# Gated linear attention plus parallel feed-forward layer with layer norms

A Trainium2 kernel in raw Bass, and a series of changes to it. Each change is traced through the code, then its result is given.

The two sequences of 1024 tokens are cut into four groups of 512 tokens, and each call `main(g, ffn, rec)` runs the attention recurrence of group `g` beside the feed-forward part and output of group `g - 1`, so there is a first call without feed-forward, a loop over groups 1 to 3, and a last call without recurrence. The sync engine loads `x`, weights and residual tiles and stores outputs; the tensor engine transposes and multiplies into the PSUM banks `acc`, `two` and `gla`. The scalar engine evacuates banks and applies activations, the vector engine does statistics, decays, state updates, weight quantisation and the final combine, and the GpSimd engine does layer-norm scalars, low halves and the residual add. Each engine has its own instruction stream, and cumulative counts on named semaphores are what order one engine's accesses after another's.

## The inputs

The reference program's inputs, by name, type and shape:

~~~text
L0_attn_x: float32 [2, 1024, 512]
L0_attn_Wq: float32 [512, 512]
L0_attn_Wk: float32 [512, 512]
L0_attn_Wv: float32 [512, 512]
L0_attn_Wg: float32 [512, 512]
L0_attn_Wo: float32 [512, 512]
L0_attn_gamma: float32 [512]
L0_attn_beta: float32 [512]
L0_ffn_up_kernel: float32 [512, 2048]
L0_ffn_up_bias: float32 [2048]
L0_ffn_down_kernel: float32 [2048, 512]
L0_ffn_down_bias: float32 [512]
~~~

## The kernel

This version passes the check below.

~~~python
from contextlib import ExitStack
import numpy as np
import concourse.bass as bass
from concourse import mybir
from concourse.alu_op_type import AluOpType as ALU
F32 = mybir.dt.float32
F16 = mybir.dt.float16
BF16 = mybir.dt.bfloat16
I32 = mybir.dt.int32
U16 = mybir.dt.uint16
U8 = mybir.dt.uint8
ACT = mybir.ActivationFunctionType
AX = mybir.AxisListType
P = 128
B, L, D, H = 2, 1024, 512, 16
HD = D // H
F = 4 * D
DT, FT = D // P, F // P
HPT = P // HD
C = 32
TB = 256
TG = B * TB
G = L // TB
NT = TG // P
NCH, CB = TG // C, TB // C
EPS = 1e-5
WS = 1024.0
LEAST = 2.0 ** -28
QB = 32
QW = 1024
EXPONENT = 0x7F800000
MAIN = [("F", 0), ("W", 0), ("F", 1), ("F", 2), ("F", 3), ("A", 0), ("U", 0), ("F", 4), ("A", 1), ("U", 1),
        ("F", 5), ("C", 1), ("X", 0), ("F", 6), ("F", 7), ("A", 2), ("U", 2), ("F", 8), ("F", 9), ("A", 3),
        ("U", 3), ("F", 10), ("S", 0), ("F", 11), ("F", 12), ("F", 13), ("F", 14), ("F", 15), ("F", 16),
        ("Y", 0), ("Y", 1), ("Y", 2), ("Y", 3)]
FFN_ITEMS = ("F", "W")
BANK_TURN = [("Ad", 0), ("Al", 0), ("U", 0), ("Ad", 1), ("Al", 1), ("U", 1), ("Ad", 2), ("Al", 2), ("U", 2),
             ("Ad", 3), ("Al", 3), ("U", 3), ("Y", 0), ("Y", 1), ("Y", 2), ("Y", 3)]
FIRST = 0
DVE_STEPS = 67
def first(g):
    return isinstance(g, int) and g == FIRST
class Tally:
    def __init__(self, sem):
        self.sem, self.base, self.n = sem, 0, 0
    def at(self, base):
        self.base, self.n = base, 0
    def mark(self, instruction):
        self.n += 1
        instruction.then_inc(self.sem, 1)
    def now(self):
        return self.base + self.n
def layer_kernel(nc, x, Wq, Wk, Wv, Wg, Wo, gamma, beta, w_up, b_up, w_dn, b_dn, ident, masks, out):
    with ExitStack() as ctx:
        def sb(name, shape, dt):
            return ctx.enter_context(nc.sbuf_tensor(name, shape, dt))
        def sem(name):
            return ctx.enter_context(nc.semaphore(name))
        wT = sb("wT", [P, 4, 2, DT, D], F16)
        woT = sb("woT", [P, 2, DT, D], F16)
        wup = sb("wup", [P, DT, F], BF16)
        wdn = sb("wdn", [P, FT, D], BF16)
        bup = sb("bup", [P, FT], F32)
        gam = sb("gam", [P, DT], F32)
        bet = sb("bet", [P, DT], F32)
        row = sb("row", [P, D], F32)
        idf = sb("idf", [P, P], F32)
        idh = sb("idh", [P, P], F16)
        msk = sb("msk", [P, 64], U8)
        half = sb("half", [P, NT], F32)
        eps = sb("eps", [P, NT], F32)
        nat = sb("nat", [P, NT, D], F32)
        hl = sb("hl", [P, NT, 2, D], F16)
        st = sb("st", [P, NT, 6], F32)
        mv = sb("mv", [P, NT, 2], F32)
        ve = sb("ve", [P, NT], F32)
        rstd = sb("rstd", [P, NT], F32)
        xr = sb("xr", [P, 2, D], F32)
        xnT = sb("xnT", [P, 2, DT, TG], F16)
        xpT = sb("xpT", [P, 2, DT, TG], F16)
        ynT = sb("ynT", [P, 2, DT, TG], F16)
        q = sb("q", [P, DT, TG], F32)
        k = sb("k", [P, DT, TG], F32)
        pre = sb("pre", [P, DT, TG], F32)
        V = sb("V", [P, DT, TG], F32)
        A = sb("A", [P, DT, NCH, C], F32)
        S = sb("S", [P, DT, B, CB + 1, HD], F32)
        Stmp = sb("Stmp", [P, DT, B, HD], F32)
        suf = sb("suf", [P, 2 * TG], F32)
        Qd = sb("Qd", [P, 2, TG], F32)
        Kd = sb("Kd", [P, 2, TG], F32)
        Q8 = sb("Q8", [P, 2, TG // 2], F32)
        K8 = sb("K8", [P, 2, TG], F32)
        Q16 = sb("Q16", [P, 2, TG // 2], F32)
        K16 = sb("K16", [P, 2, TG], F32)
        KT = sb("KT", [P, 2, TG], F32)
        hid = sb("hid", [P, 2, TG], F32)
        hh = sb("hh", [P, 2, 2, TG], F16)
        qst = ynT[:, 0, :, :].rearrange("p a b -> p (a b)").bitcast(F32)
        qx = ynT[:, 1, :, :].rearrange("p a b -> p (a b)").bitcast(F32)
        qu = hid[:, :, :].rearrange("p a b -> p (a b)")
        q0 = hh[:, 0, :, :].rearrange("p a b -> p (a b)").bitcast(BF16)
        q1 = hh[:, 1, :, :].rearrange("p a b -> p (a b)").bitcast(BF16)
        q2 = xr[:, 0, :].bitcast(BF16)
        qb = xr[:, 1, :]
        acc = [ctx.enter_context(nc.psum_tensor(f"acc{j}", [P, D], F32)) for j in range(4)]
        two = [ctx.enter_context(nc.psum_tensor(f"two{j}", [P, D], F32)) for j in range(2)]
        gla = [ctx.enter_context(nc.psum_tensor(f"gla{j}", [P, D], F32)) for j in range(2)]
        proj_bank = [two[0], two[1], gla[0], gla[1]]
        x_in = sem("x_in")
        w_in = [sem(f"w_in{m}") for m in range(5)]
        c_in = sem("c_in")
        q_in = sem("q_in")
        res_in = [sem(f"res_in{i}") for i in range(2)]
        out_done = [sem(f"out_done{i}") for i in range(2)]
        xp_copied = sem("xp_copied")
        dve_step = sem("dve_step")
        w_T = sem("w_T")
        w_hi = sem("w_hi")
        w_lo = sem("w_lo")
        wo_copy = sem("wo_copy")
        row_mm = sem("row_mm")
        row_ok = sem("row_ok")
        c_ready = sem("c_ready")
        p_ready = sem("p_ready")
        q_ready = sem("q_ready")
        q_read = sem("q_read")
        ln_stat = sem("ln_stat")
        ln_ve = sem("ln_ve")
        ln_rstd = sem("ln_rstd")
        ln_norm = sem("ln_norm")
        ln_hi = sem("ln_hi")
        ln_lo = sem("ln_lo")
        hl_T = sem("hl_T")
        hl_out = sem("hl_out")
        y_T = sem("y_T")
        proj = sem("proj")
        proj_out = sem("proj_out")
        v_out = sem("v_out")
        carry = sem("carry")
        qk_d = sem("qk_d")
        qk_l = sem("qk_l")
        qk_c = sem("qk_c")
        k_T = sem("k_T")
        a_d = sem("a_d")
        a_l = sem("a_l")
        a_d_out = sem("a_d_out")
        a_l_out = sem("a_l_out")
        u_mm = sem("u_mm")
        u_out = sem("u_out")
        s_ok = sem("s_ok")
        y_mm = sem("y_mm")
        y_out = sem("y_out")
        up_mm = sem("up_mm")
        h_f = sem("h_f")
        h_hi = sem("h_hi")
        h_lo = sem("h_lo")
        dn_mm = sem("dn_mm")
        acc_ok = sem("acc_ok")
        res_ok = sem("res_ok")
        comb = sem("comb")
        x_g = x.rearrange("b (g j p) d -> p b g j d", g=G, p=P)
        out_g = out.rearrange("b (g j p) d -> p b g j d", g=G, p=P)
        up_v = w_up.rearrange("(t p) (s n) -> t s p n", p=P, n=QW)
        dn_v = w_dn.rearrange("(s u p) n -> s p u n", p=P, u=QW // D)
        SLICES = [("up", t, s) for t in range(DT) for s in range(F // QW)] + [("dn", 0, s) for s in range(FT * D // QW)]
        def tile_of(dram, g, j):
            return dram[:, j // (NT // B), bass.ds(g, 1), j % (NT // B), :].rearrange("p a d -> p (a d)")
        def ln_index(kind, g):
            if kind == "y":
                return 2 * g + 2
            return 2 * g - 1
        def transposed_index(n):
            return n - 1 if isinstance(n, int) and n == 2 * G else n
        def bank_of(kind, dt):
            return gla[BANK_TURN.index((kind, dt)) % 2]
        def wait_apart(engine, *waits):
            waits = [(s, n if isinstance(n, int) else engine.to_reg(n)) for s, n in waits]
            engine.wait_ge(c_in, 96)
            for s, n in waits:
                engine.wait_ge(s, n)
        block = ctx.enter_context(nc.Block())
        @block.sync
        def _(sp):
            def load_x(g):
                for b in range(B):
                    sp.dma_start(nat[:, b * 2:b * 2 + 2, :],
                                 x_g[:, b, bass.ds(g, 1), :, :].rearrange("p a j d -> p (a j) d")).then_inc(x_in, 16)
            stages = [pre, k, q, V, A]
            load_x(0)
            sp.dma_start(idf[:], ident).then_inc(c_in, 16)
            sp.dma_start(Q8[:, 0, 0:64], masks).then_inc(c_in, 16)
            sp.dma_start(gam[:], gamma.rearrange("(t p) -> p t", p=P), allow_slow_non_contiguous=True).then_inc(c_in, 16)
            sp.dma_start(bet[:], beta.rearrange("(t p) -> p t", p=P), allow_slow_non_contiguous=True).then_inc(c_in, 16)
            sp.dma_start(bup[:], b_up.rearrange("(t p) -> p t", p=P), allow_slow_non_contiguous=True).then_inc(c_in, 16)
            sp.dma_start(row[:], b_dn.rearrange("(a d) -> a d", a=1).to_broadcast([P, D])).then_inc(c_in, 16)
            for m, w in enumerate((Wg, Wk, Wq, Wv, Wo)):
                dst = stages[m][:] if m < 4 else A[:].rearrange("p a b c -> p a (b c)")
                sp.dma_start(dst, w.rearrange("(t p) n -> p t n", p=P)).then_inc(w_in[m], 16)
            for n, (kind, t, s) in enumerate(SLICES):
                if n:
                    sp.wait_ge(q_read, n)
                src, dst = (up_v[t, s], qst) if kind == "up" else (dn_v[s], qst.rearrange("p (u n) -> p u n", n=D))
                sp.dma_start(dst, src).then_inc(q_in, 16)
                if n == 1:
                    sp.wait_ge(ln_lo, 4)
                    load_x(1)
            sp.wait_ge(hl_out, 4)
            sp.dma_start(xpT[:], xnT[:]).then_inc(xp_copied, 16)
            def outputs(g, more):
                for j in range(NT):
                    sp.wait_ge(comb, 4 * (g - 1) + j + 1)
                    sp.dma_start(tile_of(out_g, g - 1, j), xr[:, j % 2, :]).then_inc(out_done[j % 2], 16)
                    if j < 2:
                        sp.wait_ge(out_done[j], 32 * (g - 1) + 16)
                        sp.dma_start(xr[:, j, :], tile_of(x_g, g - 1, j + 2)).then_inc(res_in[j], 16)
                for j in range(2):
                    sp.wait_ge(out_done[j], 32 * g)
                    if more:
                        sp.dma_start(xr[:, j, :], tile_of(x_g, g, j)).then_inc(res_in[j], 16)
            sp.wait_ge(q_ready, len(SLICES))
            for j in range(2):
                sp.dma_start(xr[:, j, :], tile_of(x_g, 0, j)).then_inc(res_in[j], 16)
            with sp.Fori(1, G) as g:
                sp.wait_ge(ln_lo, 4 * (2 * g + 1))
                load_x((g + 1) % G)
                sp.wait_ge(up_mm, 16 * g)
                sp.dma_start(xpT[:], xnT[:]).then_inc(xp_copied, 16)
                outputs(g, True)
            outputs(G, False)
        @block.gpsimd
        def _(pool):
            nc.gpsimd.memset(eps[:], EPS).then_inc(p_ready, 1)
            nc.gpsimd.memset(half[:], -0.5).then_inc(p_ready, 1)
            def layer_norm(n):
                pool.wait_ge(ln_stat, 4 * n + 4)
                nc.gpsimd.tensor_tensor(ve[:], mv[:, :, 1], eps[:], ALU.add).then_inc(ln_ve, 1)
                pool.wait_ge(ln_ve, n + 1)
                nc.gpsimd.tensor_tensor(rstd[:], ve[:], half[:], ALU.pow).then_inc(ln_rstd, 1)
                for j in range(NT):
                    pool.wait_ge(ln_hi, 4 * n + j + 1)
                    nc.gpsimd.tensor_tensor(hl[:, j, 1, :], nat[:, j, :], hl[:, j, 0, :], ALU.subtract).then_inc(ln_lo, 1)
            def residual(g, j):
                pool.wait_ge(res_in[j % 2], 32 * (g - 1) + 16 * (j // 2) + 16)
                nc.gpsimd.tensor_tensor(xr[:, j % 2, :], xr[:, j % 2, :], row[:], ALU.add).then_inc(res_ok, 1)
            def main(g, ffn, rec):
                if ffn:
                    layer_norm(ln_index("y", g - 1))
                    for j in range(2):
                        residual(g, j)
                for kind, i in MAIN:
                    if kind == "F" and ffn and i < FT:
                        n = FT * (g - 1) + i
                        pool.wait_ge(h_hi, n + 1)
                        if i >= 2:
                            pool.wait_ge(dn_mm, (FT - 1) * (g - 1) + i - 1)
                        nc.gpsimd.tensor_tensor(hh[:, i % 2, 1, :], hid[:, i % 2, :], hh[:, i % 2, 0, :],
                                                ALU.subtract).then_inc(h_lo, 1)
                    if kind == "X" and rec:
                        layer_norm(ln_index("x", g + 1))
                if ffn:
                    for j in range(2, NT):
                        residual(g, j)
            pool.wait_ge(p_ready, 2)
            layer_norm(0)
            pool.wait_ge(row_ok, 1)
            main(FIRST, False, True)
            with pool.Fori(1, G) as g:
                main(g, True, True)
            main(G, True, False)
        @block.scalar
        def _(act):
            def transposed(n, dst, j):
                act.wait_ge(hl_T, 4 * transposed_index(n) + j + 1)
                src = two[j % 2][:].bitcast(F16).rearrange("p (h t c) -> p h t c", h=2, t=DT)
                nc.scalar.activation(dst[:, :, :, j * P:(j + 1) * P], src, ACT.Copy).then_inc(hl_out, 1)
            def main(g, ffn, rec):
                if rec:
                    if not first(g):
                        act.wait_ge(xp_copied, 16 * g)
                    for j in range(NT):
                        transposed(0 if first(g) else ln_index("x", g), xnT, j)
                    if ffn:
                        act.wait_ge(y_T, 4 * g)
                    for dt in range(DT):
                        n = 16 * g + 4 * dt
                        act.wait_ge(proj, n + 1)
                        nc.scalar.activation(pre[:, dt, :], proj_bank[0][:], ACT.Sigmoid, scale=1.0 / WS).then_inc(proj_out, 1)
                        act.wait_ge(proj, n + 2)
                        nc.scalar.activation(k[:, dt, :], proj_bank[1][:], ACT.Copy, scale=1.0 / WS).then_inc(proj_out, 1)
                        act.wait_ge(proj, n + 3)
                        nc.scalar.activation(q[:, dt, :], proj_bank[2][:], ACT.Copy,
                                             scale=HD ** -0.5 / WS / WS).then_inc(proj_out, 1)
                if ffn:
                    for j in range(NT):
                        transposed(ln_index("y", g - 1), ynT, j)
                for kind, i in MAIN:
                    if kind == "F" and ffn and i < FT:
                        n = FT * (g - 1) + i
                        act.wait_ge(up_mm, n + 1)
                        if i >= 2:
                            act.wait_ge(h_lo, n - 1)
                        nc.scalar.activation(hid[:, i % 2, :], two[i % 2][:], ACT.Gelu_apprx_tanh,
                                             bias=bup[:, i:i + 1]).then_inc(h_f, 1)
                        act.wait_ge(h_f, n + 1)
                        if i >= 2:
                            act.wait_ge(dn_mm, (FT - 1) * (g - 1) + i - 1)
                        nc.scalar.activation(hh[:, i % 2, 0, :], hid[:, i % 2, :], ACT.Copy).then_inc(h_hi, 1)
                    if kind == "U" and rec:
                        act.wait_ge(u_mm, 4 * g + i + 1)
                        if ffn and i == 0:
                            act.wait_ge(carry, g)
                        nc.scalar.activation(S[:, i, :, 1:, :],
                                             bank_of("U", i)[:].rearrange("p (b c v) -> p b c v", b=B, c=CB),
                                             ACT.Copy).then_inc(u_out, 1)
                    if kind == "Y" and rec:
                        act.wait_ge(y_mm, 4 * g + i + 1)
                        nc.scalar.activation(pre[:, i, :], bank_of("Y", i)[:], ACT.Copy).then_inc(y_out, 1)
            act.wait_ge(c_ready, 1)
            for m in range(5):
                for t in range(DT):
                    n = DT * m + t
                    act.wait_ge(w_T, n + 1)
                    bank = proj_bank[n % 4]
                    if m == 4:
                        if t >= 2:
                            act.wait_ge(row_mm, t - 1)
                        nc.scalar.activation(Kd[:, :, :].rearrange("p a b -> p (a b)")[:, (t % 2) * D:(t % 2 + 1) * D],
                                             bank[:], ACT.Copy).then_inc(wo_copy, 1)
                        nc.scalar.activation(woT[:, 0, t, :], bank[:], ACT.Identity,
                                             scale=gam[:, t:t + 1]).then_inc(w_hi, 1)
                    else:
                        nc.scalar.activation(wT[:, m, 0, t, :], bank[:], ACT.Copy, scale=WS).then_inc(w_hi, 1)
            main(FIRST, False, True)
            with act.Fori(1, G) as g:
                main(g, True, True)
            main(G, True, False)
        @block.vector
        def _(dve):
            chain = Tally(dve_step)
            def link(instruction):
                chain.mark(instruction)
                dve.wait_ge(dve_step, chain.now())
            def statistics(n, src, ready, count):
                for j in range(NT):
                    dve.wait_ge(ready, count(j))
                    chain.mark(nc.vector.bn_stats(st[:, j, :], src(j)))
                    wait_apart(dve, (dve_step, chain.now()))
                    nc.vector.bn_aggr(mv[:, j, :], st[:, j, :]).then_inc(ln_stat, 1)
            def normalise(n, src):
                dve.wait_ge(ln_rstd, n + 1)
                for j in range(NT):
                    nc.vector.tensor_scalar(nat[:, j, :], src(j), mv[:, j, 0:1], rstd[:, j:j + 1],
                                            ALU.subtract, ALU.mult).then_inc(ln_norm, 1)
                for j in range(NT):
                    dve.wait_ge(ln_norm, 4 * n + j + 1)
                    nc.vector.tensor_copy(hl[:, j, 0, :], nat[:, j, :]).then_inc(ln_hi, 1)
            def v_transposed(g, dt):
                dve.wait_ge(proj, 16 * g + 4 * dt + 4)
                nc.vector.transpose(V[:, dt, :], proj_bank[3][:]).then_inc(v_out, 1)
            def of(t, hf):
                return t[:, 2 * hf:2 * hf + 2, :].rearrange("p a b -> p (a b)")
            def blocks(ap, c):
                return ap.rearrange("p (n c) -> p n c", c=c)
            def double(hf, c):
                p, s = blocks(of(pre, hf), 2 * c), blocks(suf[:], 2 * c)
                n = 2 * TG // (2 * c)
                link(nc.vector.tensor_tensor(s[:, :, 0:c], s[:, :, 0:c],
                                             p[:, :, 2 * c - 1:2 * c].to_broadcast([P, n, c]), ALU.mult))
                link(nc.vector.tensor_tensor(p[:, :, c:2 * c], p[:, :, c:2 * c],
                                             p[:, :, c - 1:c].to_broadcast([P, n, c]), ALU.mult))
            def decays(g, hf):
                dve.wait_ge(proj_out, 12 * g + 6 * hf + 6)
                a = of(pre, hf)
                link(nc.vector.tensor_scalar(a, a, LEAST, None, ALU.max))
                pairs, s2 = blocks(a, 2), blocks(suf[:], 2)
                chain.mark(nc.vector.memset(s2[:, :, 1:2], 1.0))
                link(nc.vector.tensor_copy(s2[:, :, 0:1], pairs[:, :, 1:2]))
                link(nc.vector.tensor_tensor(pairs[:, :, 1:2], pairs[:, :, 1:2], pairs[:, :, 0:1], ALU.mult))
                double(hf, 2)
            def in_block(g, hf):
                if hf:
                    dve.wait_ge(a_d, 4 * g + 2)
                p, s = blocks(of(pre, hf), 8), blocks(suf[:], 8)
                qv, kv = blocks(of(q, hf), 8), blocks(of(k, hf), 8)
                qd, kd = (blocks(t[:].rearrange("p a b -> p (a b)"), 8) for t in (Qd, Kd))
                chain.mark(nc.vector.reciprocal(qd[:, :, 0:4], s[:, :, 0:4]))
                chain.mark(nc.vector.reciprocal(kd[:, :, 4:8], p[:, :, 4:8]))
                chain.mark(nc.vector.tensor_tensor(qd[:, :, 4:8], qv[:, :, 4:8], p[:, :, 4:8], ALU.mult))
                link(nc.vector.tensor_tensor(kd[:, :, 0:4], kv[:, :, 0:4], s[:, :, 0:4], ALU.mult))
                chain.mark(nc.vector.tensor_tensor(qd[:, :, 0:4], qd[:, :, 0:4], qv[:, :, 0:4], ALU.mult))
                nc.vector.tensor_tensor(kd[:, :, 4:8], kd[:, :, 4:8], kv[:, :, 4:8], ALU.mult).then_inc(qk_d, 1)
            def level(g, hf, c, Ql, Kl):
                if hf and c == 8:
                    dve.wait_ge(a_l, 4 * g + 2)
                n = 2 * TG // (2 * c)
                p, s = blocks(of(pre, hf), 2 * c), blocks(suf[:], 2 * c)
                qv, kv = blocks(of(q, hf), 2 * c), blocks(of(k, hf), 2 * c)
                ql = Ql[:].rearrange("p a (n c) -> p (a n) c", c=c)
                kl = blocks(Kl[:].rearrange("p a b -> p (a b)"), 2 * c)
                chain.mark(nc.vector.tensor_tensor(ql, qv[:, :, c:2 * c], p[:, :, c:2 * c], ALU.mult))
                nc.vector.tensor_tensor(kl[:, :, 0:c], kv[:, :, 0:c], s[:, :, 0:c], ALU.mult).then_inc(qk_l, 1)
            def whole_chunk(g, hf):
                chain.mark(nc.vector.tensor_tensor(of(q, hf), of(q, hf), of(pre, hf), ALU.mult))
                nc.vector.tensor_tensor(of(k, hf), of(k, hf), suf[:], ALU.mult).then_inc(qk_c, 1)
                dve.wait_ge(qk_c, 2 * g + hf + 1)
                if hf:
                    dve.wait_ge(u_mm, 4 * g + 2)
                nc.vector.transpose(KT[:].rearrange("p a b -> p (a b)"), of(k, hf)).then_inc(k_T, 1)
            def rest_of_chain(g, hf):
                double(hf, 4)
                level(g, hf, 8, Q8, K8)
                double(hf, 8)
                level(g, hf, 16, Q16, K16)
                double(hf, 16)
                whole_chunk(g, hf)
            def spread(m, lo, dims):
                return m[:, None, lo:lo + dims]
            def weights_out(g, dt):
                wait_apart(dve, (a_d, 4 * g + dt + 1))
                nc.vector.copy_predicated(A[:, dt, :, :], msk[:, 0:32].unsqueeze(1).to_broadcast([P, NCH, C]),
                                          bank_of("Ad", dt)[:].rearrange("p (c t) -> p c t", t=C)).then_inc(a_d_out, 1)
                wait_apart(dve, (a_l, 4 * g + dt + 1), (a_d_out, 4 * g + dt + 1))
                src = bank_of("Al", dt)
                to = A[:, dt, :, :].rearrange("p c (h u e) -> p c h u e", h=2, u=2)[:, :, :, 1, :]
                chain.mark(nc.vector.copy_predicated(
                    to, msk[:, 32:48].rearrange("p (h e) -> p h e", h=2).unsqueeze(1).to_broadcast([P, NCH, 2, 8]),
                    src[:, 0:TG // 2].rearrange("p (c h e) -> p c h e", h=2, e=8)))
                wait_apart(dve, (dve_step, chain.now()))
                nc.vector.copy_predicated(A[:, dt, :, 16:32], msk[:, 48:64].unsqueeze(1).to_broadcast([P, NCH, 16]),
                                          src[:, TG // 2:TG].rearrange("p (c t) -> p c t", t=16)).then_inc(a_l_out, 1)
            def states(g):
                dve.wait_ge(u_out, 4 * g + 4)
                dec = pre[:].rearrange("p a (b c t) -> p a b c t", b=B, c=CB)
                for c in range(CB):
                    d = dec[:, :, :, c, C - 1:C].to_broadcast([P, DT, B, HD])
                    link(nc.vector.tensor_tensor(Stmp[:], S[:, :, :, c, :], d, ALU.mult))
                    add = nc.vector.tensor_tensor(S[:, :, :, c + 1, :], S[:, :, :, c + 1, :], Stmp[:], ALU.add)
                    if c < CB - 1:
                        link(add)
                    else:
                        add.then_inc(s_ok, 1)
            def combine(g, j):
                dve.wait_ge(acc_ok, 4 * (g - 1) + j + 1)
                dve.wait_ge(res_ok, 4 * (g - 1) + j + 1)
                nc.vector.scalar_tensor_tensor(xr[:, j % 2, :], acc[j][:], 1.0 / WS, xr[:, j % 2, :],
                                               ALU.mult, ALU.add).then_inc(comb, 1)
            def quantise(n):
                kind, t, s = SLICES[n]
                dve.wait_ge(q_in, 16 * (n + 1))
                nb = QW // QB
                blk = qx.rearrange("p (n b) -> p n b", b=QB)
                amax, inv, scl = qb[:, 0:nb], qb[:, nb:2 * nb], qb[:, 2 * nb:3 * nb]
                nc.vector.transpose(qx, qst).then_inc(q_read, 1)
                dve.wait_ge(q_read, n + 1)
                link(nc.vector.tensor_reduce(amax, blk, AX.X, ALU.max, apply_absolute_value=True))
                link(nc.vector.tensor_scalar(amax, amax, 1e-30, None, ALU.max))
                e = amax.bitcast(I32)
                link(nc.vector.tensor_scalar(e, e, EXPONENT, None, ALU.bitwise_and))
                chain.mark(nc.vector.tensor_scalar(inv.bitcast(I32), e, -1.0, float(257 << 23), ALU.mult, ALU.add))
                up = 0 if kind == "up" else 10
                link(nc.vector.tensor_scalar(scl.bitcast(I32), e, float((up - 3) << 23), None, ALU.add))
                link(nc.vector.tensor_tensor(blk, blk, inv.unsqueeze(2).to_broadcast([P, nb, QB]), ALU.mult))
                link(nc.vector.tensor_scalar(qu.bitcast(I32), qx.bitcast(I32), 0x7FFFFFFF, None, ALU.bitwise_and))
                chain.mark(nc.vector.tensor_scalar(q0, qu, 0.5, None, ALU.is_ge))
                link(nc.vector.tensor_scalar(q1, qu, 1.5, None, ALU.is_ge))
                link(nc.vector.tensor_scalar(qu, qu, 2.0, 12.0, ALU.max, ALU.min))
                chain.mark(nc.vector.tensor_tensor(q0, q0, q1, ALU.add))
                high = qu.bitcast(U16).rearrange("p (n two) -> p n two", two=2)[:, :, 1]
                r = q2.bitcast(U16)
                link(nc.vector.tensor_scalar(r, high, 32.0, None, ALU.add))
                link(nc.vector.tensor_scalar(r, r, 0xFFC0, None, ALU.bitwise_and))
                link(nc.vector.tensor_tensor(q0, q0, q2, ALU.add))
                link(nc.vector.scalar_tensor_tensor(q0.rearrange("p (n b) -> p n b", b=QB),
                                                    q0.rearrange("p (n b) -> p n b", b=QB), -2.0,
                                                    scl.unsqueeze(2).to_broadcast([P, nb, QB]), ALU.add, ALU.mult))
                sign = qx.bitcast(U16).rearrange("p (n two) -> p n two", two=2)[:, :, 1]
                link(nc.vector.scalar_tensor_tensor(q0.bitcast(U16), sign, 0x8000, q0.bitcast(U16),
                                                    ALU.bitwise_and, ALU.bitwise_or))
                dst = (wup[:, t, s * QW:(s + 1) * QW] if kind == "up" else
                       wdn[:, s * (QW // D):(s + 1) * (QW // D), :].rearrange("p a b -> p (a b)"))
                nc.vector.transpose(dst, q0).then_inc(q_ready, 1)
                dve.wait_ge(q_ready, n + 1)
            def main(g, ffn, rec, slices=()):
                slices = list(slices)
                def some(n):
                    for _ in range(n):
                        if slices:
                            quantise(slices.pop(0))
                y_src = lambda j: acc[j][:]
                if ffn:
                    n = ln_index("y", g - 1)
                    statistics(n, y_src, y_T, lambda j: 4 * (g - 1) + j + 1)
                    dve.wait_ge(hl_T, 4 * transposed_index(n))
                    normalise(n, y_src)
                if rec:
                    if ffn:
                        nc.vector.tensor_copy(S[:, :, :, 0, :], S[:, :, :, CB, :]).then_inc(carry, 1)
                    v_transposed(g, 0)
                    v_transposed(g, 1)
                    decays(g, 0)
                    v_transposed(g, 2)
                    in_block(g, 0)
                    v_transposed(g, 3)
                    rest_of_chain(g, 0)
                for kind, i in MAIN:
                    if not rec and kind not in FFN_ITEMS:
                        continue
                    if kind == "C":
                        decays(g, 1)
                        in_block(g, 1)
                        rest_of_chain(g, 1)
                        some(1)
                    if kind == "X":
                        n = ln_index("x", g + 1)
                        statistics(n, lambda j: nat[:, j, :], x_in, lambda j: 32 * (g + 2))
                        dve.wait_ge(hl_T, 4 * transposed_index(n))
                        normalise(n, lambda j: nat[:, j, :])
                    if kind == "A":
                        some(1)
                        weights_out(g, i)
                    if kind == "S":
                        some(2)
                        states(g)
                    if kind == "F" and i == FT and ffn:
                        for j in range(NT):
                            combine(g, j)
                some(len(slices))
            dve.wait_ge(c_in, 96)
            chain.mark(nc.vector.tensor_copy(idh[:], idf[:]))
            chain.mark(nc.vector.tensor_copy(msk[:], Q8[:, 0, 0:64]))
            chain.mark(nc.vector.memset(K8[:], 0.0))
            chain.mark(nc.vector.memset(K16[:], 0.0))
            chain.mark(nc.vector.memset(S[:, :, :, 0, :], 0.0))
            link(nc.vector.tensor_copy(Qd[:].rearrange("p a b -> p (a b)")[:, 0:DT * P].rearrange("p (t c) -> p t c", c=P),
                                       bet[:].unsqueeze(2).to_broadcast([P, DT, P])))
            nc.vector.tensor_scalar(gam[:], gam[:], WS, None, ALU.mult).then_inc(c_ready, 1)
            statistics(0, lambda j: nat[:, j, :], x_in, lambda j: 32)
            normalise(0, lambda j: nat[:, j, :])
            dve.wait_ge(c_ready, 1)
            for m in range(5):
                for t in range(DT):
                    dve.wait_ge(w_hi, DT * m + t + 1)
                    bank = proj_bank[(DT * m + t) % 4]
                    dst, hi, s = ((woT[:, 1, t, :], woT[:, 0, t, :], gam[:, t:t + 1]) if m == 4 else
                                  (wT[:, m, 1, t, :], wT[:, m, 0, t, :], WS))
                    nc.vector.scalar_tensor_tensor(dst, bank[:], s, hi, ALU.mult, ALU.subtract).then_inc(w_lo, 1)
            dve.wait_ge(row_mm, DT)
            nc.vector.tensor_tensor(row[:], row[:], acc[0][:], ALU.add).then_inc(row_ok, 1)
            dve.wait_ge(w_T, 5 * DT)
            link(nc.vector.memset(A[:], 0.0))
            main(FIRST, False, True, range(len(SLICES)))
            before = chain.now()
            with dve.Fori(1, G) as g:
                chain.at(before + (g - 1) * DVE_STEPS)
                main(g, True, True)
                assert chain.n == DVE_STEPS, chain.n
            chain.at(before + (G - 1) * DVE_STEPS)
            main(G, True, False)
        @block.tensor
        def _(pe):
            def halves_T(n, j):
                pe.wait_ge(ln_lo, 4 * n + j + 1)
                if j >= 2:
                    pe.wait_ge(hl_out, 4 * transposed_index(n) + j - 1)
                bank = two[j % 2][:].bitcast(F16).rearrange("p (h t c) -> p h t c", h=2, t=DT)
                for h in range(2):
                    for t in range(DT):
                        last = nc.tensor.transpose(bank[:, h, t, :], hl[:, j, h, t * P:(t + 1) * P], idh[:])
                last.then_inc(hl_T, 1)
            def project(g, dt):
                for m in range(4):
                    if dt and m < 3:
                        pe.wait_ge(proj_out, 12 * g + 3 * (dt - 1) + m + 1)
                    if dt and m == 3:
                        pe.wait_ge(v_out, 4 * g + dt)
                    for t in range(DT):
                        w = wT[:, m, :, t, dt * P:(dt + 1) * P]
                        for a, b in ((0, 0), (0, 1), (1, 0)):
                            last = nc.tensor.matmul(proj_bank[m][:], w[:, a, :], xnT[:, b, t, :],
                                                    start=(t == 0 and (a, b) == (0, 0)), stop=(t == DT - 1 and a == 1))
                    last.then_inc(proj, 1)
            def up(g, f):
                n = FT * (g - 1) + f
                if f >= 2:
                    pe.wait_ge(h_f, n - 1)
                for t in range(DT):
                    for b in range(2):
                        last = nc.tensor.matmul(two[f % 2][:], wup[:, t, f * P:(f + 1) * P], xpT[:, b, t, :],
                                                start=(t == 0 and b == 0), stop=(t == DT - 1 and b == 1))
                last.then_inc(up_mm, 1)
            def down(g, f):
                pe.wait_ge(h_lo, FT * (g - 1) + f + 1)
                for j in range(NT):
                    for b in range(2):
                        last = nc.tensor.matmul(acc[j][:], hh[:, f % 2, b, j * P:(j + 1) * P], wdn[:, f, :],
                                                start=False, stop=(f == FT - 1 and b == 1))
                    if f == FT - 1:
                        last.then_inc(acc_ok, 1)
                if f < FT - 1:
                    last.then_inc(dn_mm, 1)
            def output_projection(g):
                for j in range(NT):
                    for t in range(DT):
                        for a, b in ((0, 0), (0, 1), (1, 0)):
                            nc.tensor.matmul(acc[j][:], ynT[:, a, t, j * P:(j + 1) * P], woT[:, b, t, :],
                                             start=(t == 0 and (a, b) == (0, 0)), stop=False)
            def turn(g, kind, dt):
                n = BANK_TURN.index((kind, dt))
                if n < 2:
                    return []
                k2, d2 = BANK_TURN[n - 2]
                return [({"Ad": a_d_out, "Al": a_l_out, "U": u_out, "Y": y_out}[k2], 4 * g + d2 + 1)]
            def tiles(dst, lhsT, rhs, start=True, stop=True):
                for i in range(HPT):
                    r = slice(HD * i, HD * (i + 1))
                    last = nc.tensor.matmul(dst[r], lhsT[r], rhs[r], start=start, stop=stop)
                return last
            def weights(g, dt):
                l = dt % 2
                wait_apart(pe, *turn(g, "Ad", dt), (qk_d, 2 * g + dt // 2 + 1))
                bank = bank_of("Ad", dt)
                for c in range(NCH):
                    r = slice(C * c, C * (c + 1))
                    last = tiles(bank[:, r], Kd[:, l, r], Qd[:, l, r])
                last.then_inc(a_d, 1)
                wait_apart(pe, *turn(g, "Al", dt), (qk_l, 4 * g + 2 * (dt // 2) + 2))
                bank = bank_of("Al", dt)
                for c in range(NCH):
                    r, h = slice(C * c, C * (c + 1)), slice(16 * c, 16 * (c + 1))
                    tiles(bank[:, h], K8[:, l, r], Q8[:, l, h])
                    last = tiles(bank[:, TG // 2 + 16 * c:TG // 2 + 16 * (c + 1)], K16[:, l, r], Q16[:, l, h])
                last.then_inc(a_l, 1)
            def chunk_states(g, dt):
                wait_apart(pe, *turn(g, "U", dt), (k_T, 2 * g + dt // 2 + 1), (v_out, 4 * g + dt + 1))
                for c in range(NCH):
                    r = slice(C * c, C * (c + 1))
                    last = tiles(bank_of("U", dt)[:, r], KT[:, dt % 2, r], V[:, dt, r])
                last.then_inc(u_mm, 1)
            def outputs(g, dt):
                wait_apart(pe, *turn(g, "Y", dt), (a_l_out, 4 * g + dt + 1), (s_ok, g + 1))
                for c in range(NCH):
                    r = slice(C * c, C * (c + 1))
                    tiles(bank_of("Y", dt)[:, r], V[:, dt, r], A[:, dt, c, :], True, False)
                    last = tiles(bank_of("Y", dt)[:, r], S[:, dt, c // CB, c % CB, :], q[:, dt, r], False, True)
                last.then_inc(y_mm, 1)
            def main(g, ffn, rec):
                if rec:
                    for j in range(NT):
                        halves_T(0 if first(g) else ln_index("x", g), j)
                if ffn:
                    for j in range(NT):
                        pe.wait_ge(y_out, 4 * g)
                        for t in range(DT):
                            last = nc.tensor.transpose(acc[j][:, t * P:(t + 1) * P], pre[:, t, j * P:(j + 1) * P], idf[:])
                        last.then_inc(y_T, 1)
                if rec:
                    pe.wait_ge(hl_out, (4 if first(g) else 4 * ln_index("x", g) + 4))
                    for dt in range(DT):
                        project(g, dt)
                    pe.wait_ge(proj_out, 12 * g + 12)
                    pe.wait_ge(v_out, 4 * g + 4)
                if ffn:
                    n = ln_index("y", g - 1)
                    for j in range(NT):
                        halves_T(n, j)
                for kind, i in MAIN:
                    if kind == "F" and ffn:
                        if i == 0:
                            pe.wait_ge(hl_out, 4 * transposed_index(ln_index("y", g - 1)) + 4)
                            pe.wait_ge(xp_copied, 16 * g)
                            pe.wait_ge(q_ready, len(SLICES))
                        if i < FT:
                            up(g, i)
                        if i:
                            down(g, i - 1)
                    if kind == "W" and ffn:
                        output_projection(g)
                    if kind == "A" and rec:
                        weights(g, i)
                    if kind == "U" and rec:
                        chunk_states(g, i)
                    if kind == "Y" and rec:
                        outputs(g, i)
                if ffn and rec:
                    pe.wait_ge(comb, 4 * g)
            pe.wait_ge(c_in, 96)
            for m in range(5):
                pe.wait_ge(w_in[m], 16)
                stage = (pre, k, q, V, A)[m]
                for t in range(DT):
                    n = DT * m + t
                    if n >= 4:
                        pe.wait_ge(w_lo, n - 3)
                    bank = proj_bank[n % 4]
                    for o in range(DT):
                        src = stage[:, o, t * P:(t + 1) * P] if m < 4 else stage[:, o, :, :].rearrange("p a b -> p (a b)")[:, t * P:(t + 1) * P]
                        last = nc.tensor.transpose(bank[:, o * P:(o + 1) * P], src, idf[:])
                    last.then_inc(w_T, 1)
                    if m == 4:
                        pe.wait_ge(wo_copy, t + 1)
                        mm = nc.tensor.matmul(acc[0][:], Qd[:].rearrange("p a b -> p (a b)")[:, t * P:(t + 1) * P],
                                              Kd[:].rearrange("p a b -> p (a b)")[:, (t % 2) * D:(t % 2 + 1) * D],
                                              start=(t == 0), stop=(t == DT - 1))
                        mm.then_inc(row_mm, 1)
            pe.wait_ge(w_lo, 5 * DT)
            main(FIRST, False, True)
            with pe.Fori(1, G) as g:
                main(g, True, True)
            main(G, True, False)
_INS = ["L0_attn_x", "L0_attn_Wq", "L0_attn_Wk", "L0_attn_Wv", "L0_attn_Wg", "L0_attn_Wo", "L0_attn_gamma",
        "L0_attn_beta", "L0_ffn_up_kernel", "L0_ffn_up_bias", "L0_ffn_down_kernel", "L0_ffn_down_bias"]
def constants():
    s = np.arange(P)[:, None] % C
    t, u = np.arange(C)[None, :], np.arange(16)[None, :]
    in_block = (s // 8 == t // 8) & (s <= t)
    t8 = 16 * (u // 8) + 8 + u % 8
    level8 = (s // 16 == t8 // 16) & (s % 16 < 8)
    level16 = (s < 16) & (u >= 0)
    return np.eye(P, dtype=np.float32), np.concatenate([in_block, level8, level16], axis=1).astype(np.float32)
def kernel(**inputs):
    import numpy as _np
    import concourse.bacc as _bacc
    from concourse import mybir as _mybir
    from concourse.bass_utils import run_bass_kernel_spmd as _run
    nc = _bacc.Bacc("TRN2", target_bir_lowering=False, num_devices=1)
    arrays, args = {}, []
    ident, masks = constants()
    named = [(name, _np.ascontiguousarray(inputs[name])) for name in _INS] + [("ident", ident), ("masks", masks)]
    for name, a in named:
        arrays[f"in_{name}_dram"] = a
        args.append(nc.dram_tensor(f"in_{name}_dram", a.shape, _mybir.dt.from_np(a.dtype), kind="ExternalInput").ap())
    out = nc.dram_tensor("out_0_dram", (B, L, D), _mybir.dt.float32, kind="ExternalOutput").ap()
    layer_kernel(nc, *args, out)
    r = _run(nc, [arrays], core_ids=[0])
    return r.results[0]["out_0_dram"]
~~~

## The check

Each version is built for the chip and then run in the instruction-level simulator with its race detector on. The run must end, and the outputs must be finite and agree with the reference within bounds. A version can fail by a data race (a PSUM bank conflict among them), a semaphore race, a deadlock, NaN or inf, wrong values, a read of memory that it has not written, or a refusal by the build. The simulator fills memory that was never written with NaN and refuses most reads of bytes that still belong to an earlier tile.

## Change 1, to the kernel above

~~~diff
--- before.py
+++ after.py
@@ -189,7 +189,7 @@
             stages = [pre, k, q, V, A]
             load_x(0)
             sp.dma_start(idf[:], ident).then_inc(c_in, 16)
-            sp.dma_start(Q8[:, 0, 0:64], masks).then_inc(c_in, 16)
+            sp.dma_start(msk[:], masks).then_inc(c_in, 16)
             sp.dma_start(gam[:], gamma.rearrange("(t p) -> p t", p=P), allow_slow_non_contiguous=True).then_inc(c_in, 16)
             sp.dma_start(bet[:], beta.rearrange("(t p) -> p t", p=P), allow_slow_non_contiguous=True).then_inc(c_in, 16)
             sp.dma_start(bup[:], b_up.rearrange("(t p) -> p t", p=P), allow_slow_non_contiguous=True).then_inc(c_in, 16)
@@ -207,27 +207,29 @@
                     load_x(1)
             sp.wait_ge(hl_out, 4)
             sp.dma_start(xpT[:], xnT[:]).then_inc(xp_copied, 16)
-            def outputs(g, more):
+            def outputs(g):
                 for j in range(NT):
                     sp.wait_ge(comb, 4 * (g - 1) + j + 1)
                     sp.dma_start(tile_of(out_g, g - 1, j), xr[:, j % 2, :]).then_inc(out_done[j % 2], 16)
                     if j < 2:
                         sp.wait_ge(out_done[j], 32 * (g - 1) + 16)
                         sp.dma_start(xr[:, j, :], tile_of(x_g, g - 1, j + 2)).then_inc(res_in[j], 16)
+            with sp.Fori(1, G) as g:
+                sp.wait_ge(q_ready, len(SLICES))
                 for j in range(2):
-                    sp.wait_ge(out_done[j], 32 * g)
-                    if more:
-                        sp.dma_start(xr[:, j, :], tile_of(x_g, g, j)).then_inc(res_in[j], 16)
-            sp.wait_ge(q_ready, len(SLICES))
-            for j in range(2):
-                sp.dma_start(xr[:, j, :], tile_of(x_g, 0, j)).then_inc(res_in[j], 16)
-            with sp.Fori(1, G) as g:
+                    sp.wait_ge(out_done[j], 32 * (g - 1))
+                    sp.dma_start(xr[:, j, :], tile_of(x_g, g - 1, j)).then_inc(res_in[j], 16)
                 sp.wait_ge(ln_lo, 4 * (2 * g + 1))
                 load_x((g + 1) % G)
                 sp.wait_ge(up_mm, 16 * g)
                 sp.dma_start(xpT[:], xnT[:]).then_inc(xp_copied, 16)
-                outputs(g, True)
-            outputs(G, False)
+                outputs(g)
+            for j in range(2):
+                sp.wait_ge(out_done[j], 32 * (G - 1))
+                sp.dma_start(xr[:, j, :], tile_of(x_g, G - 1, j)).then_inc(res_in[j], 16)
+            outputs(G)
+            for j in range(2):
+                sp.wait_ge(out_done[j], 32 * G)
         @block.gpsimd
         def _(pool):
             nc.gpsimd.memset(eps[:], EPS).then_inc(p_ready, 1)
@@ -276,8 +278,7 @@
                 nc.scalar.activation(dst[:, :, :, j * P:(j + 1) * P], src, ACT.Copy).then_inc(hl_out, 1)
             def main(g, ffn, rec):
                 if rec:
-                    if not first(g):
-                        act.wait_ge(xp_copied, 16 * g)
+                    act.wait_ge(xp_copied, 16 * g)
                     for j in range(NT):
                         transposed(0 if first(g) else ln_index("x", g), xnT, j)
                     if ffn:
@@ -528,7 +529,6 @@
                 some(len(slices))
             dve.wait_ge(c_in, 96)
             chain.mark(nc.vector.tensor_copy(idh[:], idf[:]))
-            chain.mark(nc.vector.tensor_copy(msk[:], Q8[:, 0, 0:64]))
             chain.mark(nc.vector.memset(K8[:], 0.0))
             chain.mark(nc.vector.memset(K16[:], 0.0))
             chain.mark(nc.vector.memset(S[:, :, :, 0, :], 0.0))
@@ -649,6 +649,7 @@
                     for j in range(NT):
                         halves_T(0 if first(g) else ln_index("x", g), j)
                 if ffn:
+                    pe.wait_ge(comb, 4 * (g - 1))
                     for j in range(NT):
                         pe.wait_ge(y_out, 4 * g)
                         for t in range(DT):
@@ -717,7 +718,7 @@
     t8 = 16 * (u // 8) + 8 + u % 8
     level8 = (s // 16 == t8 // 16) & (s % 16 < 8)
     level16 = (s < 16) & (u >= 0)
-    return np.eye(P, dtype=np.float32), np.concatenate([in_block, level8, level16], axis=1).astype(np.float32)
+    return np.eye(P, dtype=np.float32), np.concatenate([in_block, level8, level16], axis=1).astype(np.uint8)
 def kernel(**inputs):
     import numpy as _np
     import concourse.bacc as _bacc
~~~

The change loads `masks` as uint8 directly into `msk`, moves the first residual loads of `xr` to the head of each iteration, adds a `comb` wait before the `acc` transposes, and makes the `xp_copied` wait unconditional. Two things are to be checked: whether each load into `xr` follows the last use of that slot, and whether `msk` has landed before `copy_predicated` reads it.

Before the first load, `xr` serves `quantise` as `q2` and `qb`; the 16 slices each end in `.then_inc(q_ready, 1)`, and `sp.wait_ge(q_ready, len(SLICES))` precedes the load. In group `g` slot `j` holds tiles `j` and `j + 2`. The second load waits `out_done[j]` at `32 * (g - 1) + 16`, the finished store of tile `j`; the next head waits for both stores of every earlier group: 32, 64, then 96 after the loop. A store waits `comb`, and `combine` waits `res_ok`, so add and combine precede it. Every load follows the slot's last use.

`msk` and `masks` are both uint8, 128 by 64. That DMA is one of six on `c_in`, and 6 × 16 = 96 is what the vector engine waits for in setup and again in `wait_apart` before the predicated copies. The masks have landed.

`16 * g` is 0 for group 0, met at once. `comb` at `4 * (g - 1)` asks for four marks per earlier group, which `combine` gives.

Verdict: it passes the check.

Result: the version passed the check.

## Change 2, on top of change 1

~~~diff
--- before.py
+++ after.py
@@ -683,8 +683,6 @@
                         chunk_states(g, i)
                     if kind == "Y" and rec:
                         outputs(g, i)
-                if ffn and rec:
-                    pe.wait_ge(comb, 4 * g)
             pe.wait_ge(c_in, 96)
             for m in range(5):
                 pe.wait_ge(w_in[m], 16)
~~~

The change removes the tensor engine's wait on `comb` at the end of `main`, leaving the wait at the head of the `ffn` branch. Two things are to be checked: whether every write to `acc` in the next group follows the `combine` reads of the previous one, and whether the instructions issued before the remaining `comb` wait, such as `halves_T`, touch only banks guarded by other semaphores.

The tensor engine writes `acc` in three parts of `main`: the transposes of `pre`, `output_projection` and `down`. All stand after `pe.wait_ge(comb, 4 * (g - 1))`. `combine` marks `comb` on its own instruction, four times per group, so the thresholds 0, 4 and 8 in the loop and 12 in `main(G, True, False)` are the totals of all earlier groups. Every `combine` read is finished before the next group's first write to `acc`. Dropping a wait adds no new condition, so nothing can newly block.

Ahead of that wait stands only `halves_T`, which writes `two[j % 2]`, a separate 2048-byte bank. The earlier group's last readers of `two` are the Gelu activations 14 and 15. `down(g, 15)` waits for `h_lo` at `16 * (g - 1) + 16`; the subtract behind it waits `h_hi`, and that copy waits `h_f`, so both reads are over. For group 1 the earlier user is `project`, closed by `pe.wait_ge(proj_out, 12 * g + 12)`. Tiles 2 and 3 wait `hl_out`.

Verdict: it passes the check.

Result: the version passed the check.

## Change 3, on top of change 2

~~~diff
--- before.py
+++ after.py
@@ -716,7 +716,7 @@
     t8 = 16 * (u // 8) + 8 + u % 8
     level8 = (s // 16 == t8 // 16) & (s % 16 < 8)
     level16 = (s < 16) & (u >= 0)
-    return np.eye(P, dtype=np.float32), np.concatenate([in_block, level8, level16], axis=1).astype(np.uint8)
+    return np.eye(P, dtype=np.float32), np.concatenate([in_block, level8, level16], axis=1).astype(np.float32)
 def kernel(**inputs):
     import numpy as _np
     import concourse.bacc as _bacc
~~~

The change makes `constants` return the masks as float32 instead of uint8, with the DMA into `msk` left as it is. Two things are to be checked: whether the element type of `masks` is one that the `sp.dma_start` into `msk` can take, and whether `msk` receives the predicate bytes that `copy_predicated` expects.

`kernel` declares each DRAM input with `_mybir.dt.from_np(a.dtype)`, so `masks` is now a float32 tensor of 128 by 64. `msk` is allocated as `sb("msk", [P, 64], U8)`. The line `sp.dma_start(msk[:], masks).then_inc(c_in, 16)` therefore has a 4-byte source type and a 1-byte destination type, which makes it a casting transfer. It is issued from the sync engine, whose transfers use hardware descriptor generation. The Trainium skill, on its page "DMA: Bandwidth & Descriptors", ties a cast during DMA to transfers issued from GpSimd and says that the build enforces this. The sync program is rejected at this line.

The mask has 32 + 16 + 16 = 64 columns, and `weights_out` reads `msk` in the slices `0:32`, `32:48` and `48:64`, one predicate byte per column. A float32 row is 256 bytes against the 64 of `msk`, so a plain byte copy cannot supply those predicates. The build stops at the transfer, and `copy_predicated` is never run.

Verdict: the build refuses it.

Result: the version was refused by the build.

~~~text
ValueError: only gpsimd can initiate dmas that cast (dtypes that differ, or float32r to float32r), but attempted to cast in_=AP(tensor=DRamTensorHandle(name='in_masks_dram', shape=VecI64([128, 64]), dtype=dt.float32, base_partition=0, manual_sbuf_range=None, manual_base_name=None, donated_from=None), offset=0, ap=[[64, 128], [1, 64]], const_val=None, runtime_checks=(), dep_tracking_offset=None) to out=AP(tensor=SBTensorHandle(name='msk', shape=VecI64([128, 64]), dtype=dt.uint8, base_partition=0, manual_sbuf_range=None, manual_base_name=None, donated_from=None), offset=0, ap=[[64, 128], [1, 64]], const_val=None, runtime_checks=(), dep_tracking_offset=None)
  line 733, in kernel: layer_kernel(nc, *args, out)
  line 183, in layer_kernel: @block.sync
  line 192, in _: sp.dma_start(msk[:], masks).then_inc(c_in, 16)
~~~
